# Chain attention: weights, running maxima and the lane iota used directly from one PSUM bank, with the SBUF copies dropped

A Trainium2 kernel in raw Bass, reviewed for correctness before it was run.

## The reference

~~~python
import numpy as np
import jax
import jax.numpy as jnp
def _softmax(x, axis=-1):
    return jax.nn.softmax(x, axis=axis)
def _gelu(x):
    return jax.nn.gelu(x, approximate=True)
def _silu(x):
    return jax.nn.silu(x)
def _sigmoid(x):
    return jax.nn.sigmoid(x)
def _layernorm(x, axis=-1, eps=1e-05):
    m = jnp.mean(x, axis=axis, keepdims=True)
    v = jnp.var(x, axis=axis, keepdims=True)
    return (x - m) / jnp.sqrt(v + eps)
def _scatter_add(tgt, idx, src, axis=0):
    return tgt.at[idx].add(src)
def _segment_sum(src, seg, n):
    return jax.ops.segment_sum(src, seg, n)
kernel_name = 'mk_gnn_ffn_d1_gnn_r8_027913'
def setup_inputs(seed: int=0):
    np.random.seed(seed)
    _w = jnp.asarray
    def _rec_inputs():
        import jax
        import jax.numpy as jnp
        _gk = jax.random.key(seed)
        x = -0.0003713 + 1 * jax.random.normal(jax.random.fold_in(_gk, 1), (6250, 256), jnp.float32)
        src = jax.random.randint(jax.random.fold_in(_gk, 2), (100000,), 0, 6250, jnp.int32)
        dst = jnp.minimum((6250 * jax.random.uniform(jax.random.fold_in(_gk, 3), (100000,)) ** 2.0).astype(jnp.int32), 49999)
        _o = jnp.argsort(dst, stable=True)
        src = src[_o]
        dst = dst[_o]
        return (x, src, dst)
    x, src, dst = _rec_inputs()
    def _L0_gnn_setup():
        import jax, jax.numpy as jnp
        import numpy as np
        N_NODES = 6250
        N_EDGES = 100000
        IN_FEAT = 256
        OUT_FEAT = 64
        NHEAD = 4
        ALPHA = 0.2
        key = jax.random.key(seed)
        k_x, k_e, k_w, k_al, k_ar = jax.random.split(key, 5)
        x = jax.random.normal(k_x, (N_NODES, IN_FEAT), dtype=jnp.float32)
        edge = jax.random.randint(k_e, (2, N_EDGES), 0, N_NODES, dtype=jnp.int64)
        stdv_w = np.sqrt(6.0 / (IN_FEAT + OUT_FEAT * NHEAD))
        W = jax.random.uniform(k_w, (IN_FEAT, OUT_FEAT * NHEAD), minval=-stdv_w, maxval=stdv_w, dtype=jnp.float32)
        stdv_a = np.sqrt(6.0 / (NHEAD + OUT_FEAT))
        a_l = jax.random.uniform(k_al, (1, NHEAD, OUT_FEAT), minval=-stdv_a, maxval=stdv_a, dtype=jnp.float32)
        a_r = jax.random.uniform(k_ar, (1, NHEAD, OUT_FEAT), minval=-stdv_a, maxval=stdv_a, dtype=jnp.float32)
        return {'x': x, 'edge': edge, 'W': W, 'a_l': a_l, 'a_r': a_r}
    _L0_gnn_all = _L0_gnn_setup()
    _L0_gnn_in = {k: v for k, v in _L0_gnn_all.items() if k in ('W', 'a_l', 'a_r')}
    del _L0_gnn_all
    def _L0_ffn_setup():
        import jax, jax.numpy as jnp
        import numpy as np
        B, N, D = (16, 512, 256)
        NUM_EXPERTS, TOP_K, HEADS = (4, 2, 4)
        N_EDGES = 131072
        LN_EPS = 1e-05
        def _layernorm(x, g, b):
            mu = x.mean(-1, keepdims=True)
            var = ((x - mu) ** 2).mean(-1, keepdims=True)
            return (x - mu) * jax.lax.rsqrt(var + LN_EPS) * g + b
        def _forward(x, edge_index, W_gat, att_src, att_dst, b_gat, ln_gamma, ln_beta, W1, b1, W2, b2):
            Bc, Nc, Dc = x.shape
            M = Bc * Nc
            x_flat = x.reshape(M, Dc)
            h = (x_flat @ W_gat).reshape(M, HEADS, NUM_EXPERTS)
            loops = jnp.arange(M, dtype=edge_index.dtype)
            src = jnp.concatenate([edge_index[0], loops])
            dst = jnp.concatenate([edge_index[1], loops])
            a_src = (h * att_src).sum(-1)
            a_dst = (h * att_dst).sum(-1)
            e = jax.nn.leaky_relu(a_src[src] + a_dst[dst], negative_slope=0.2)
            e_max = jax.ops.segment_max(e, dst, num_segments=M)
            ee = jnp.exp(e - e_max[dst])
            denom = jax.ops.segment_sum(ee, dst, num_segments=M)
            alpha = ee / (denom[dst] + 1e-16)
            msg = h[src] * alpha[:, :, None]
            agg = jax.ops.segment_sum(msg, dst, num_segments=M).reshape(M, HEADS * NUM_EXPERTS) + b_gat
            scores = _layernorm(agg, ln_gamma, ln_beta).reshape(M, HEADS, NUM_EXPERTS).mean(1)
            scores = scores.reshape(Bc, Nc, NUM_EXPERTS)
            topk_s, topk_i = jax.lax.top_k(scores, TOP_K)
            w = jax.nn.softmax(topk_s, axis=-1)
            out = jnp.zeros_like(x)
            for ei in range(NUM_EXPERTS):
                g = jnp.where(topk_i == ei, w, 0.0).sum(-1)
                hh = jax.nn.gelu(x @ W1[ei] + b1[ei], approximate=False)
                out = out + g[..., None] * (hh @ W2[ei] + b2[ei])
            return out
        key = jax.random.key(seed)
        ks = jax.random.split(key, 8)
        s = 0.05
        return {'x': jax.random.normal(ks[0], (B, N, D), jnp.float32), 'W_gat': jax.random.normal(ks[1], (D, HEADS * NUM_EXPERTS), jnp.float32) * s, 'att_src': jax.random.normal(ks[2], (HEADS, NUM_EXPERTS), jnp.float32) * s, 'att_dst': jax.random.normal(ks[3], (HEADS, NUM_EXPERTS), jnp.float32) * s, 'b_gat': jnp.zeros((HEADS * NUM_EXPERTS,), jnp.float32), 'ln_gamma': jnp.ones((HEADS * NUM_EXPERTS,), jnp.float32), 'ln_beta': jnp.zeros((HEADS * NUM_EXPERTS,), jnp.float32), 'W1': jax.random.normal(ks[4], (NUM_EXPERTS, D, 2 * D), jnp.float32) * s, 'b1': jnp.zeros((NUM_EXPERTS, 2 * D), jnp.float32), 'W2': jax.random.normal(ks[5], (NUM_EXPERTS, 2 * D, D), jnp.float32) * s, 'b2': jnp.zeros((NUM_EXPERTS, D), jnp.float32), 'edge_index': jax.random.randint(ks[6], (2, N_EDGES), 0, B * N, jnp.int32)}
    _L0_ffn_all = _L0_ffn_setup()
    _L0_ffn_in = {k: v for k, v in _L0_ffn_all.items() if k in ('W_gat', 'att_src', 'att_dst', 'b_gat', 'ln_gamma', 'ln_beta', 'W1', 'b1', 'W2', 'b2', 'edge_index')}
    del _L0_ffn_all
    return {'x': x, 'src': src, 'dst': dst, 'L0_gnn_W': _L0_gnn_in['W'], 'L0_gnn_a_l': _L0_gnn_in['a_l'], 'L0_gnn_a_r': _L0_gnn_in['a_r'], 'L0_ffn_W_gat': _L0_ffn_in['W_gat'], 'L0_ffn_att_src': _L0_ffn_in['att_src'], 'L0_ffn_att_dst': _L0_ffn_in['att_dst'], 'L0_ffn_b_gat': _L0_ffn_in['b_gat'], 'L0_ffn_ln_gamma': _L0_ffn_in['ln_gamma'], 'L0_ffn_ln_beta': _L0_ffn_in['ln_beta'], 'L0_ffn_W1': _L0_ffn_in['W1'], 'L0_ffn_b1': _L0_ffn_in['b1'], 'L0_ffn_W2': _L0_ffn_in['W2'], 'L0_ffn_b2': _L0_ffn_in['b2'], 'L0_ffn_edge_index': _L0_ffn_in['edge_index']}
def reference(x, src, dst, L0_gnn_W, L0_gnn_a_l, L0_gnn_a_r, L0_ffn_W_gat, L0_ffn_att_src, L0_ffn_att_dst, L0_ffn_b_gat, L0_ffn_ln_gamma, L0_ffn_ln_beta, L0_ffn_W1, L0_ffn_b1, L0_ffn_W2, L0_ffn_b2, L0_ffn_edge_index):
    import jax
    import jax.numpy as jnp
    def _L0_gnn_ref(x, edge, W, a_l, a_r):
        import jax, jax.numpy as jnp
        import numpy as np
        N_NODES = 6250
        N_EDGES = 100000
        IN_FEAT = 256
        OUT_FEAT = 64
        NHEAD = 4
        ALPHA = 0.2
        N = x.shape[0]
        H, F = (a_l.shape[1], a_l.shape[2])
        h = (x @ W).reshape(N, H, F)
        h_l = (a_l * h).sum(-1)
        h_r = (a_r * h).sum(-1)
        row, col = (edge[0], edge[1])
        e = jax.nn.leaky_relu(h_l[row] + h_r[col], ALPHA)
        m = jax.lax.stop_gradient(jax.ops.segment_max(e, row, num_segments=N))
        ex = jnp.exp(e - m[row])
        denom = jax.ops.segment_sum(ex, row, num_segments=N)[row]
        att = ex / jnp.maximum(denom, jnp.asarray(1e-16, ex.dtype))
        msg = att[:, :, None] * h[col]
        out = jax.ops.segment_sum(msg, row, num_segments=N)
        return out.reshape(N, H * F)
    def _L0_ffn_ref(x, W_gat, att_src, att_dst, b_gat, ln_gamma, ln_beta, W1, b1, W2, b2, edge_index):
        import jax, jax.numpy as jnp
        import numpy as np
        B, N, D = (16, 512, 256)
        NUM_EXPERTS, TOP_K, HEADS = (4, 2, 4)
        N_EDGES = 131072
        LN_EPS = 1e-05
        def _layernorm(x, g, b):
            mu = x.mean(-1, keepdims=True)
            var = ((x - mu) ** 2).mean(-1, keepdims=True)
            return (x - mu) * jax.lax.rsqrt(var + LN_EPS) * g + b
        def _forward(x, edge_index, W_gat, att_src, att_dst, b_gat, ln_gamma, ln_beta, W1, b1, W2, b2):
            Bc, Nc, Dc = x.shape
            M = Bc * Nc
            x_flat = x.reshape(M, Dc)
            h = (x_flat @ W_gat).reshape(M, HEADS, NUM_EXPERTS)
            loops = jnp.arange(M, dtype=edge_index.dtype)
            src = jnp.concatenate([edge_index[0], loops])
            dst = jnp.concatenate([edge_index[1], loops])
            a_src = (h * att_src).sum(-1)
            a_dst = (h * att_dst).sum(-1)
            e = jax.nn.leaky_relu(a_src[src] + a_dst[dst], negative_slope=0.2)
            e_max = jax.ops.segment_max(e, dst, num_segments=M)
            ee = jnp.exp(e - e_max[dst])
            denom = jax.ops.segment_sum(ee, dst, num_segments=M)
            alpha = ee / (denom[dst] + 1e-16)
            msg = h[src] * alpha[:, :, None]
            agg = jax.ops.segment_sum(msg, dst, num_segments=M).reshape(M, HEADS * NUM_EXPERTS) + b_gat
            scores = _layernorm(agg, ln_gamma, ln_beta).reshape(M, HEADS, NUM_EXPERTS).mean(1)
            scores = scores.reshape(Bc, Nc, NUM_EXPERTS)
            topk_s, topk_i = jax.lax.top_k(scores, TOP_K)
            w = jax.nn.softmax(topk_s, axis=-1)
            out = jnp.zeros_like(x)
            for ei in range(NUM_EXPERTS):
                g = jnp.where(topk_i == ei, w, 0.0).sum(-1)
                hh = jax.nn.gelu(x @ W1[ei] + b1[ei], approximate=False)
                out = out + g[..., None] * (hh @ W2[ei] + b2[ei])
            return out
        return _forward(x, edge_index, W_gat, att_src, att_dst, b_gat, ln_gamma, ln_beta, W1, b1, W2, b2)
    edge_index = jnp.stack([src, dst])
    x = x + _L0_gnn_ref(_layernorm(x, axis=-1), edge_index, L0_gnn_W, L0_gnn_a_l, L0_gnn_a_r)
    x = x + _L0_ffn_ref(_layernorm(x, axis=-1)[None], L0_ffn_W_gat, L0_ffn_att_src, L0_ffn_att_dst, L0_ffn_b_gat, L0_ffn_ln_gamma, L0_ffn_ln_beta, L0_ffn_W1, L0_ffn_b1, L0_ffn_W2, L0_ffn_b2, L0_ffn_edge_index)[0]
    return x
_drawn_inputs = setup_inputs
def setup_inputs(seed=0):
    import zlib
    import numpy as np
    out = dict(_drawn_inputs(seed))
    spreads = {'L0_ffn_b_gat': (0.0, 0.1),
     'L0_ffn_ln_gamma': (1.0, 0.2),
     'L0_ffn_ln_beta': (0.0, 0.1),
     'L0_ffn_b1': (0.0, 0.1),
     'L0_ffn_b2': (0.0, 0.1)}
    factors = {}
    for name, (base, spread) in spreads.items():
        noise = np.random.default_rng([zlib.crc32(name.encode()), seed]).standard_normal(out[name].shape)
        drawn = base * np.exp(spread * noise) if base else spread * noise
        out[name] = jnp.asarray(drawn.astype(out[name].dtype))
    for name, factor in factors.items():
        out[name] = (out[name] * factor).astype(out[name].dtype)
    return out
~~~

## The kernel before

This version passed the check below.

Parts that the change does not touch are left out, as marked.

~~~python
import numpy as np
from contextlib import ExitStack
import concourse.bass as bass
from concourse import mybir
from concourse.alu_op_type import AluOpType as ALU
F32 = mybir.dt.float32
F16 = mybir.dt.float16
BF16 = mybir.dt.bfloat16
I32 = mybir.dt.int32
ACT = mybir.ActivationFunctionType
AX_X = mybir.AxisListType.X
P = 128
LANE_BITS = 7
HEADS = 4
UNIT2 = 64
BIG = 1e30
SLOPE = 0.2
TINY = 1e-16
EPS = 1e-5
ROW_BITS = 13
COL_BITS = 13
CODE_BASE = 0x3C000000
LAST_CODE = 2.0 - 2.0 ** -10
NOWHERE = 1 << 20
BATCH = 7
# ... lines 26 to 40 left out
class Semaphores:
    def __init__(self, nc):
        self.nc, self.held = nc, []
    def new(self, name):
        self.held.append(self.nc.alloc_semaphore(name))
# ... lines 46 to 50 left out
SLOT_BITS = 17
SLOTS = 1 << (SLOT_BITS - LANE_BITS)
# ... lines 53 to 56 left out
HOME, TURNED = range(0, SLOT_BITS - LANE_BITS), range(LANE_BITS, SLOT_BITS)
# ... lines 58 to 61 left out
def runs_of(bits, *layouts):
# ... lines 63 to 69 left out
    return out
def pairs(buf, offset, dims):
    whole = buf[:, :]
    return bass.AP(whole.tensor, whole.offset + offset, [list(whole.ap[0])] + [[s, n] for s, n in dims])
# ... lines 74 to 89 left out
SHORT, LONG = 9, SLOT_BITS - 9
class Sort:
    def __init__(self, nc, sems, q, ctx, tag, edges, key_dram, val_dram, n_nodes, c, psum):
        def sb(name, s, dt=F32):
            return ctx.enter_context(nc.sbuf_tensor(f"{tag}_{name}", s, dt))
# ... lines 95 to 143 left out
    def high_stages(self, v, k):
        n = k - SHORT - 1
        d, cur = k if k < SLOT_BITS else None, None
        for a in range(k - 1, LANE_BITS - 1, -1):
            to = (a + LANE_BITS + 1) % 2
            dst = topped(TURNED, k) if a > LANE_BITS else layout(*cut_bits(k), *kept_bits(k))
            if cur is None:
                src = layout(*kept_bits(k - 1), *cut_bits(k - 1)) if n else layout(*range(10, SLOT_BITS), 7, 8, 9)
                one, _, low, high = exchange_views(self.psum, src, self.buf[to], dst, a, d)
                two = pairs(self.half, 0, [list(x) for x in one.ap][1:])
                v.wait_ge(self.s_turned, 4 * n + 2)
                v.wait_ge(self.s_half, 3 * n + 1)
            else:
# ... lines 157 to 162 left out
    def low_stages(self, v, k):
        n = k - SHORT - 1
        d, lay, top = k if k < SLOT_BITS else None, layout(*range(LANE_BITS), *cut_bits(k)), cut_bits(k)[-1]
        for value in range(2):
            one, _, low, high = exchange_views(self.psum, lay, self.buf[0], lay, LANE_BITS - 1, d, (top, value))
            v.wait_ge(self.s_turned, 4 * n + 3 + value)
            v.wait_ge(self.s_half, 3 * n + 2 + value)
            self.exchange(v, one, turned_half(self.half, value * SLOTS // 4, one), low, high)
# ... lines 171 to 175 left out
    def copy_over(self, a, n):
        a.wait_ge(self.s_turned, n * 4 + 1)
        a.activation(self.half[:, :], self.psum[:, SLOTS // 2:SLOTS], ACT.Copy).then_inc(self.s_half, 1)
    def copy_back(self, a, n):
        for value in range(2):
            a.wait_ge(self.s_turned, n * 4 + (3 + value))
            bank = self.psum[:, value * SLOTS // 2:(value + 1) * SLOTS // 2].rearrange("p (c b i) -> p c b i", b=2, i=P // 2)
            a.activation(self.half[:, value * SLOTS // 4:(value + 1) * SLOTS // 4].rearrange("p (c i) -> p c i", i=P // 2),
                         bank[:, :, 1, :], ACT.Copy).then_inc(self.s_half, 1)
    def turn_over(self, pe, n):
        pe.wait_ge(self.s_over, n + 1)
        for at in range(8):
            e = (at + 4) % 8
            last = pe.transpose(self.psum[:, e * P:(e + 1) * P], self.buf[0][:, e * P:(e + 1) * P], self.c["ident"][:, :])
            if at % 4 == 3:
                last.then_inc(self.s_turned, 1)
    def turn_back(self, pe, n):
        pe.wait_ge(self.s_back, n + 1)
        for e in range(8):
            last = pe.transpose(self.psum[:, e * P:(e + 1) * P], pairs(self.buf[1], e, [(8, P)]), self.c["ident"][:, :])
            if e % 4 == 3:
                last.then_inc(self.s_turned, 1)
    def long_levels(self, v):
        for k in range(SHORT + 1, SLOT_BITS + 1):
# ... lines 200 to 209 left out
class RunIndex:
    def __init__(self, nc, ctx, tag, J, n_tiles):
        def sb(name, s, dt=F32):
            return ctx.enter_context(nc.sbuf_tensor(f"{tag}_{name}", s, dt))
        T = n_tiles
# ... lines 215 to 219 left out
class CountTiles:
    def __init__(self, nc, ctx, n_tiles, psum):
        def sb(name, s, dt=F32):
            return ctx.enter_context(nc.sbuf_tensor(f"count_{name}", s, dt))
        T = n_tiles
# ... lines 225 to 229 left out
class Counts:
    GROUP = 8
# ... lines 232 to 251 left out
    def hots(self, v, r, per_round, i):
# ... lines 253 to 257 left out
        v.tensor_tensor(t.hot_t[:, i % 4, :, :], t.tile16[:, at].unsqueeze(1).to_broadcast([P, t.T, G]),
                        c["each16"][:, 0:t.T, :], ALU.is_equal).then_inc(self.s_hot, 1)
    def positions(self, v, start_idx):
        t, T, q = self.t, self.t.T, self.q
# ... lines 262 to 297 left out
class Runs:
    def __init__(self, sems, q, tag, index, order, tiles, c):
        assert index.J == SLOTS and order.rows == P and order.cols == SLOTS
        self.index, self.J, self.q, self.c, self.code = index, index.J, q, c, order.out
# ... lines 302 to 337 left out
class Spread:
    def __init__(self, nc, sems, q, ctx, tag, runs, own, own_table):
        def sb(name, s, dt=F32):
            return ctx.enter_context(nc.sbuf_tensor(f"{tag}_{name}", s, dt))
        def sem(name):
            return sems.new(f"{tag}_{name}")
        J = runs.J
        self.runs, self.own, self.own_table, self.J, self.q = runs, own, own_table, J, q
        self.starts = nc.dram_tensor(f"{tag}_starts", [P * J, HEADS], F32, kind="Internal").ap()
# ... lines 347 to 380 left out
class Attend:
    RING = 3
    def __init__(self, nc, top, q, ctx, tag, runs, own_edge, carry, table, D, unit, dve_heads):
        def sb(name, s, dt=F32):
            return ctx.enter_context(nc.sbuf_tensor(f"{tag}_{name}", s, dt))
        def sem(name):
            return top.new(f"{tag}_{name}")
        J, U, W = runs.J, unit, D + 2 * HEADS
# ... lines 389 to 391 left out
        self.sums = nc.dram_tensor(f"{tag}_sums", [P * J, W], F32, kind="Internal").ap()
# ... lines 393 to 401 left out
    def gpsimd(self, g):
        U, TW = self.U, self.D + HEADS
# ... lines 404 to 411 left out
    def sync(self, sp):
        U = self.U
        sums = self.sums.rearrange("(p j) w -> p j w", p=P)
        for u in range(self.units):
            z = u % self.RING
            sp.wait_ge(self.s_scanned, u + 1)
            if self.dve_heads < HEADS:
                sp.wait_ge(self.s_high, u + 1)
            sp.dma_start(sums[:, u * U:(u + 1) * U, :], self.ring[z][:, :, :]).then_inc(self.s_stored[z], 16)
        for z in range(self.RING):
            sp.wait_ge(self.s_stored[z], 16 * len(range(z, self.units, self.RING)))
    def vector(self, v):
        U, D, F, W, runs = self.U, self.D, self.F, self.W, self.runs
# ... lines 425 to 429 left out
        for u in range(self.units):
# ... lines 431 to 454 left out
            if self.dve_heads == HEADS:
                q.step(v.tensor_copy(rows[:, :, D + HEADS:W], high[:, :, 1:U + 1].rearrange("p h u -> p u h")))
            v.wait_ge(self.s_exp, u + 1)
            weight, decay = self.factor[:, 0, :, :], self.factor[:, 1, :, :]
            n, step = self.dve_heads, max(1, 1024 // (self.dve_heads * F))
# ... lines 460 to 468 left out
            for f in range(D):
                if f == n * F:
                    v.wait_ge(self.s_msg, u + 1)
                q.step(v.tensor_tensor_scan(rows[:, :, f], decay[:, f // F, :], rows[:, :, f], self.carry[:, f:f + 1],
                                            ALU.mult, ALU.add))
# ... lines 474 to 478 left out
    def exponents(self, a, u):
        a.wait_ge(self.s_drop, u + 1)
        a.activation(self.factor[:, :, :, :], self.drop[:, :, :, :], ACT.Exp).then_inc(self.s_exp, 1)
    def scalar(self, a):
        U, D, F = self.U, self.D, self.F
        for u in range(self.units):
            rows, high = self.ring[u % self.RING], self.high[u % 2]
            self.exponents(a, u)
            a.activation(rows[:, :, D + HEADS:D + 2 * HEADS], high[:, :, 1:U + 1].rearrange("p h u -> p u h"),
                         ACT.Copy).then_inc(self.s_high, 1)
            a.wait_ge(self.s_exp, u + 1)
            for h in range(self.dve_heads, HEADS):
                for k in range(U):
                    last = a.activation(rows[:, k, h * F:(h + 1) * F], rows[:, k, h * F:(h + 1) * F], ACT.Copy,
                                        scale=self.factor[:, 0, h, k:k + 1])
            last.then_inc(self.s_msg, 1)
class Collect:
    SPACE = (3 + 4 * HEADS) * P
    def __init__(self, nc, top, q, ctx, tag, runs, att, acc, c, space, psum=None, stored=()):
        def sb(name, s, dt=F32):
            return ctx.enter_context(nc.sbuf_tensor(f"{tag}_{name}", s, dt))
        def sem(name):
            return top.new(f"{tag}_{name}")
        def ps(name):
            return ctx.enter_context(nc.psum_tensor(f"{tag}_{name}", [P, 512], F32))
        self.runs, self.att, self.acc, self.c, self.stored = runs, att, acc, c, stored
        W = att.W
# ... lines 506 to 519 left out
    def fix(self, g):
# ... lines 521 to 531 left out
        g.indirect_dma_start(att.sums, bass.IndirectOffsetOnAxis(ap=runs.fix_idx[:, 0:1], axis=0),
                             self.part[:, :], None, bounds_check=limit, oob_is_err=False).then_inc(self.s_put, 16)
        g.wait_ge(self.s_empty, 2)
        g.wait_ge(self.s_put, 16)
# ... lines 536 to 586 left out
    def scalar(self, a):
# ... lines 588 to 590 left out
        a.activation(self.shareT[:, :, :], self.ps_turn[:, 0:HEADS * P].rearrange("p (h q) -> p h q", h=HEADS), ACT.Copy)\
            .then_inc(self.s_turned, 1)
        a.wait_ge(self.s_two, 1)
        a.activation(self.scale[:, :, :], self.two[:, :, :], ACT.Exp).then_inc(self.s_scale, 1)
    def tensor(self, pe):
# ... lines 596 to 604 left out
        last.then_inc(self.s_turn, 1)
        pe.wait_ge(self.s_turned, 1)
        for h in range(HEADS):
            pe.matmul(self.ps_sum[:, h * F:(h + 1) * F], self.shareT[:, h, :], att.carry[:, h * F:(h + 1) * F],
# ... lines 609 to 612 left out
class Normalise:
    def tiles(self, nc, ctx, sems, tag, q, c, x_dram, w_dram, own_dram, far_dram, n_tiles):
        def sb(name, s, dt=F32):
            return ctx.enter_context(nc.sbuf_tensor(f"{tag}_{name}", s, dt))
        def sem(name):
            return sems.new(f"{tag}_{name}")
        T, D, DIM = n_tiles, w_dram.shape[1], x_dram.shape[1]
        K = DIM // P
# ... lines 621 to 706 left out
class First(Normalise):
    def __init__(self, nc, sems, q, ctx, c, x_dram, w_dram, own_dram, far_dram, own, table, own_table):
        sb, sem = self.tiles(nc, ctx, sems, "np1", q, c, x_dram, w_dram, own_dram, far_dram, own.shape[1])
        def ps(name):
            return ctx.enter_context(nc.psum_tensor(f"np1_{name}", [P, 512], F32))
# ... lines 712 to 715 left out
    def store(self, sp):
# ... lines 717 to 722 left out
        for z in range(2):
            sp.wait_ge(self.s_tab[z], 16 * len(range(z, self.batches, 2)))
        sp.wait_ge(self.s_own, 16)
    def scalar(self, a):
        K, TW = self.K, self.D + HEADS
# ... lines 728 to 733 left out
        def project(t):
# ... lines 735 to 738 left out
            a.activation(self.rows[:, g % 2, t % BATCH, :], self.psH[t % 2][:, 0:TW], ACT.Copy)
            a.activation(self.own[:, t, :], self.psH[t % 2][:, TW:TW + HEADS], ACT.Copy).then_inc(self.s_rows, 1)
        for t in range(self.T):
            if t % BATCH == 0:
# ... lines 743 to 752 left out
    def tensor(self, pe):
        W = self.D + 2 * HEADS
# ... lines 755 to 768 left out
class Middle(Normalise):
    def __init__(self, nc, sems, q, ctx, c, col, x_dram, x_mid, w_dram, own_dram, far_dram, xnT, rows, table, own_table):
        sb, sem = self.tiles(nc, ctx, sems, "mid", q, c, x_dram, w_dram, own_dram, far_dram, col.runs.T)
        def ps(name):
            return ctx.enter_context(nc.psum_tensor(f"mid_{name}", [P, 512], F32))
# ... lines 774 to 778 left out
    def store(self, sp):
        TW = self.D + HEADS
        def kept(g):
            at = slice(g * BATCH, (g + 1) * BATCH)
            sp.wait_ge(self.s_rows, g + 1)
            sp.dma_start(self.table.rearrange("(t p) d -> p t d", p=P)[:, at, :], self.rows[:, at, 0:TW]).then_inc(self.s_tab, 16)
            sp.dma_start(self.own_table.rearrange("(t p) h -> p t h", p=P)[:, at, :], self.rows[:, at, TW:TW + HEADS])\
                .then_inc(self.s_tab, 16)
# ... lines 787 to 816 left out
    def scalar(self, a):
        K, TW = self.K, self.D + HEADS
        def keep(t):
            a.wait_ge(self.s_pt, t + 1)
            a.activation(self.xnT[:, :, t * P:(t + 1) * P], self.psT[t % 2][:, 0:K * P].rearrange("p (k n) -> p k n", k=K),
                         ACT.Copy).then_inc(self.s_xnT, 1)
        def project(g):
            a.wait_ge(self.s_ph, g + 1)
# ... lines 825 to 838 left out
    def tensor(self, pe):
        K, W = self.K, self.D + 2 * HEADS
# ... lines 841 to 857 left out
class Experts:
    BT = 7
    def __init__(self, nc, ctx, xnT, w1_dram, b1_dram, w2_dram, n_tiles):
        E, DIM, HID = w1_dram.shape
# ... lines 862 to 865 left out
        def sb(name, s, dt=F32):
            return ctx.enter_context(nc.sbuf_tensor(f"ffn_{name}", s, dt))
        def sem(name):
            return ctx.enter_context(nc.semaphore(f"ffn_{name}"))
# ... lines 870 to 872 left out
        self.products = nc.dram_tensor("products", [E, n_tiles * P, DIM], F32, kind="Internal").ap()
        self.psH = [ctx.enter_context(nc.psum_tensor(f"ffn_psH{i}", [P, 2, 512], F32)) for i in range(2)]
        self.psY = [ctx.enter_context(nc.psum_tensor(f"ffn_psY{i}", [P, 512], F32)) for i in range(4)]
        self.s_w, self.s_h, self.s_hid, self.s_y, self.s_prod = sem("w"), sem("h"), sem("hid_made"), sem("y"), sem("prod")
        self.s_kept = [sem("kept0"), sem("kept1")]
    def sync(self, sp):
        E, K = self.E, self.K
# ... lines 880 to 953 left out
class Mix:
    def __init__(self, nc, ctx, c, gate, products, b2_dram, x_dram, out_dram):
# ... lines 956 to 959 left out
        def sb(name, s, dt=F32):
            return ctx.enter_context(nc.sbuf_tensor(f"mix_{name}", s, dt))
        def sem(name):
            return ctx.enter_context(nc.semaphore(f"mix_{name}"))
# ... lines 964 to 967 left out
        self.psG = [ctx.enter_context(nc.psum_tensor(f"mix_psG{i}", [P, 512], F32)) for i in range(2)]
        self.psT = [ctx.enter_context(nc.psum_tensor(f"mix_psT{i}", [P, 512], F32)) for i in range(2)]
# ... lines 970 to 973 left out
    def sync(self, sp):
        B, T, N = self.B, self.T, self.N
# ... lines 976 to 985 left out
    def scalar(self, a):
        for t in range(self.T):
            a.wait_ge(self.s_turn, t + 1)
            if t >= 2:
                a.wait_ge(self.s_bias, t - 1)
            a.activation(self.gateT[:, t % 2, :], self.psT[t % 2][0:self.E, 0:P], ACT.Copy).then_inc(self.s_gateT, 1)
        B, T, N = self.B, self.T, self.N
        full = N // P
        for i in range(T // B):
            a.wait_ge(self.s_v, (i + 1) * B * self.PER)
            lo, hi = i * B, min((i + 1) * B, full)
            a.dma_start(self.out_dram[lo * P:hi * P, :].rearrange("(t p) d -> p t d", p=P), self.x[:, lo:hi, :])\
                .then_inc(self.s_out, 16)
        if full < T:
            a.dma_start(self.out_dram[full * P:N, :], self.x[0:N - full * P, full, :]).then_inc(self.s_out, 16)
        a.wait_ge(self.s_out, 16 * (T // B + (full < T)))
    def tensor(self, pe):
        pe.wait_ge(self.s_b2, 16)
# ... lines 1004 to 1014 left out
    def vector(self, v):
        B, E = self.B, self.E
# ... lines 1017 to 1039 left out
LIVE = P - 1
SHORT_ROUNDS, TURNING = 1, 4
GROUPS = 3
WIDE = 33
CHAINS = GROUPS * WIDE
UNIT_STEPS = 30
class ChainIndex:
    def __init__(self, nc, ctx, tag, edges, n_tiles, kept):
        def sb(name, s, dt=F32):
            return ctx.enter_context(nc.sbuf_tensor(f"{tag}_{name}", s, dt))
# ... lines 1050 to 1053 left out
        M, T = self.M, n_tiles
# ... lines 1055 to 1058 left out
class ChainRuns:
    def __init__(self, nc, sems, q, ctx, tag, index, flat, tiles, att, own, own_table, starts, c):
# ... lines 1061 to 1081 left out
        self.row0 = ctx.enter_context(nc.sbuf_tensor(f"{tag}_row0", [WIDE, GROUPS, HEADS], F32))
        self.div = [ctx.enter_context(nc.sbuf_tensor(f"{tag}_div{i}", [P, x.T], F32)) for i in range(4)]
        self.div_i = ctx.enter_context(nc.sbuf_tensor(f"{tag}_div_i", [P, x.T], I32))
        self.units = nc.dram_tensor(f"{tag}_own_units", [K, GROUPS, WIDE, LIVE * HEADS], F32, kind="Internal").ap()
# ... lines 1086 to 1125 left out
    COUNT_ROUNDS = 5
    def vector(self, v):
        x, q, c, counts = self.index, self.q, self.c, self.counts
        M, K = x.M, x.steps
# ... lines 1130 to 1187 left out
        q.wait()
        do(v.tensor_scalar(chain, chain, x.first_row[0:CHAINS, 0:1], None, ALU.is_equal))
        whole, rest, quotient, step = [t[0:CHAINS, 0:1] for t in self.div]
        do(v.tensor_reduce(whole, chain, AX_X, ALU.add))
# ... lines 1192 to 1210 left out
    def fill_runs(self, v):
        x, q = self.index, self.q
        v.wait_ge(self.s_row0, 16 * GROUPS)
        v.wait_ge(self.s_seed, 16 * GROUPS)
# ... lines 1215 to 1223 left out
    def turn_index(self, pe, which, rows):
        x, ident = self.index, self.c["ident"]
        half = x.chunks // 2
        for k in range(x.steps):
# ... lines 1228 to 1232 left out
    def tensor(self, pe):
        counts = self.counts
        pe.wait_ge(self.s_colf, 1)
        self.turn_index(pe, 0, self.colf.rearrange("p g (k l) -> p g k l", k=self.index.steps))
        counts.begin_counts(pe)
        per_round = self.J // counts.GROUP // self.COUNT_ROUNDS
# ... lines 1239 to 1244 left out
class ChainAttend:
    SUB, NSUB = 11, 3
    def __init__(self, nc, top, q, ctx, tag, index, carry, table, D, c):
        def sb(name, s, dt=F32):
            return ctx.enter_context(nc.sbuf_tensor(f"{tag}_{name}", s, dt))
        def sem(name):
            return top.new(f"{tag}_{name}")
        x, W = index, D + 2 * HEADS
        self.index, self.carry, self.table, self.c, self.q = index, carry, table, c, q
        self.D, self.W, self.F, self.TW = D, W, D // HEADS, D + HEADS
        assert self.SUB * self.NSUB == WIDE
        self.sums = nc.dram_tensor(f"{tag}_sums", [x.rows, W], F32, kind="Internal").ap()
        self.ring = [sb(f"ring{z}", [P, WIDE, W]) for z in range(GROUPS)]
        self.idx = sb("idx", [P, GROUPS, WIDE], I32)
        self.own = [sb(f"own{z}", [WIDE, LIVE, HEADS]) for z in range(GROUPS)]
        self.score, self.high = sb("score", [WIDE, HEADS, LIVE]), sb("high", [WIDE, HEADS, LIVE])
        self.ends = sb("ends", [WIDE, LIVE])
        self.held = sb("held", [WIDE, GROUPS, HEADS])
        self.drop, self.both = sb("drop", [WIDE, HEADS, P]), sb("both", [WIDE, 2 * HEADS, P])
        self.turned = [sb(f"turned{z}", [P, 2 * HEADS, WIDE]) for z in range(GROUPS)]
        self.hot = sb("hot", [P, self.NSUB, self.SUB, P])
        self.psE = ctx.enter_context(nc.psum_tensor(f"{tag}_psE", [P, HEADS, P], F32))
        self.psW = ctx.enter_context(nc.psum_tensor(f"{tag}_psW", [P, 512], F32))
        self.psS = [ctx.enter_context(nc.psum_tensor(f"{tag}_psS{i}", [P, 2, 512], F32)) for i in range(2)]
        self.pairs = [(a, min(a + 2, self.SUB)) for a in range(0, self.SUB, 2)]
        self.s_rows = [sem(f"rows{z}") for z in range(GROUPS)]
        self.s_stored = [sem(f"stored{z}") for z in range(GROUPS)]
        self.s_tail = [sem(f"tail{z}") for z in range(GROUPS)]
        self.s_own = [sem(f"own{z}") for z in range(GROUPS)]
        self.s_idx, self.s_e, self.s_taken, self.s_drop = sem("idx"), sem("e"), sem("taken"), sem("drop")
        self.s_exp, self.s_back, self.s_turned, self.s_msg = sem("exp"), sem("back"), sem("turned"), sem("msg")
        self.s_sum, self.s_out, self.s_carry = sem("sum"), sem("out"), sem("carry_in")
        self.s_pad_pe, self.s_pad_pool = sem("pad_pe"), sem("pad_pool")
    def gather(self, g, n, z):
        g.wait_ge(self.s_stored[z], n(16, 16))
        g.sem_inc(self.s_pad_pool, 1)
        g.tensor_copy(self.idx[:, z, :], self.index.col[:, bass.ds(n(CHAINS, z * WIDE), WIDE)]).then_inc(self.s_idx, 1)
        g.wait_ge(self.s_idx, n(GROUPS, z + 1))
        g.sem_inc(self.s_pad_pool, 1)
        for k in range(WIDE):
            g.indirect_dma_start(self.ring[z][:, k, 0:self.TW], None, self.table,
                                 bass.IndirectOffsetOnAxis(ap=self.idx[:, z, k:k + 1], axis=0)).then_inc(self.s_rows[z], 16)
    def sync(self, sp, own_units):
        x, K, TW = self.index, self.index.steps, self.TW
        sums = self.sums.rearrange("(l c) w -> l c w", l=P)
        pairs_per_unit = self.NSUB * len(self.pairs)
        for z in range(GROUPS):
            sp.dma_start(self.own[z][:, :, :].rearrange("p l h -> p (l h)"), own_units[0, z, :, :]).then_inc(self.s_own[z], 16)
        def unit(r, z, first, more):
            if not first:
                sp.wait_ge(self.s_rows[z], r * (16 * WIDE) + 16 * WIDE)
                sp.wait_ge(self.s_stored[z], r * 16 + 16)
                sp.dma_start(self.ring[z][LIVE:P, :, 0:TW],
                             sums[LIVE - 1:LIVE, bass.ds(r * CHAINS + (z * WIDE - CHAINS), WIDE), 0:TW])\
                    .then_inc(self.s_tail[z], 16)
            sp.wait_ge(self.s_out, r * (GROUPS * (pairs_per_unit + 1)) + ((z + 1) * (pairs_per_unit + 1) + 2))
            sp.dma_start(sums[:, bass.ds(r * CHAINS + z * WIDE, WIDE), :], self.ring[z][:, :, :])\
                .then_inc(self.s_stored[z], 16)
            if more:
# ... lines 1304 to 1318 left out
    def begin_tensor(self, pe):
        pe.sem_inc(self.s_sum, self.NSUB * len(self.pairs))
    def turn_scores(self, pe, n, z):
        rows, D, ident = self.ring[z], self.D, self.c["ident"]
        pe.wait_ge(self.s_rows[z], n(16 * WIDE, 16 * WIDE))
        pe.wait_ge(self.s_taken, n(GROUPS, z + 1))
        pe.sem_inc(self.s_pad_pe, 1)
        for h in range(HEADS):
            last = pe.transpose(self.psE[0:WIDE, h, 0:LIVE], rows[0:LIVE, :, D + h], ident[0:LIVE, 0:LIVE])
        last.then_inc(self.s_e, 1)
        pe.wait_ge(self.s_exp, n(GROUPS, z + 1))
        pe.wait_ge(self.s_turned, n(GROUPS, z + 1))
        pe.sem_inc(self.s_pad_pe, 1)
        for k in range(2 * HEADS):
            last = pe.transpose(self.psW[:, k * WIDE:(k + 1) * WIDE], self.both[:, k, :], ident[0:WIDE, 0:WIDE])
        last.then_inc(self.s_back, 1)
    def add_runs(self, pe, n, z):
        rows, TW, NP = self.ring[z], self.TW, len(self.pairs)
        per = self.NSUB * NP
        for b in range(self.NSUB):
            pe.wait_ge(self.s_msg, n(GROUPS * self.NSUB, z * self.NSUB + b + 1))
            for i, (lo, hi) in enumerate(self.pairs):
                at = (z * self.NSUB + b) * NP + i
                pe.wait_ge(self.s_out, n(GROUPS * (per + 1), at + 2 + (at - 2) // per))
                for k in range(lo, hi):
                    last = pe.matmul(self.psS[at % 2][:, k - lo, 0:TW], self.hot[:, b, k, :],
                                     rows[:, b * self.SUB + k, 0:TW], start=True, stop=True)
                last.then_inc(self.s_sum, 1)
    def begin_scalar(self, a):
        a.sem_inc(self.s_out, 2)
        a.sem_inc(self.s_turned, 1)
    def weigh(self, a, n, z):
        TW, W = self.TW, self.W
        a.wait_ge(self.s_drop, n(GROUPS, z + 1))
        a.activation(self.both[:, 0:HEADS, :], self.drop[:, :, :], ACT.Exp).then_inc(self.s_exp, 1)
        a.wait_ge(self.s_back, n(GROUPS, z + 1))
        a.activation(self.turned[z][:, :, :], self.psW[:, 0:2 * HEADS * WIDE].rearrange("p (n u) -> p n u", u=WIDE),
                     ACT.Copy).then_inc(self.s_turned, 1)
        a.wait_ge(self.s_turned, n(GROUPS, z + 2))
        a.activation(self.ring[z][:, :, TW:W], self.turned[z][:, HEADS:2 * HEADS, :].rearrange("p h u -> p u h"), ACT.Copy)\
            .then_inc(self.s_out, 1)
    def take_sums(self, a, n, z):
        rows, TW, NP = self.ring[z], self.TW, len(self.pairs)
        per = self.NSUB * NP
        for b in range(self.NSUB):
            for i, (lo, hi) in enumerate(self.pairs):
                at = (z * self.NSUB + b) * NP + i
                a.wait_ge(self.s_sum, n(GROUPS * per, at + 1 + per))
                a.activation(rows[:, b * self.SUB + lo:b * self.SUB + hi, 0:TW], self.psS[at % 2][:, 0:hi - lo, 0:TW],
                             ACT.Copy).then_inc(self.s_out, 1)
    def free_slots(self, v):
        for z in range(GROUPS - 1):
            v.sem_inc(self.s_stored[z], 16)
    def begin_vector(self, v):
        q = self.q
        q.eng = v
        for z in range(GROUPS):
            v.sem_inc(self.s_tail[z], 16)
        q.step(v.memset(self.held[:, :, :], -BIG))
        q.step(v.memset(self.carry[:, :], 0.0))
        q.step(v.memset(self.both[:, :, :], 0.0))
        q.wait()
        v.sem_inc(self.s_taken, 1)
    def one_hots(self, v, n, z):
        x, SUB, NP, c, q = self.index, self.SUB, len(self.pairs), self.c, self.q
        for b in range(self.NSUB):
            v.wait_ge(self.s_sum, n(GROUPS * self.NSUB * NP, (z * self.NSUB + b + 1) * NP))
            q.step(v.tensor_tensor(self.hot[:, b, :, :],
                                   x.end_lane[:, bass.ds(n(CHAINS, z * WIDE + b * SUB), SUB)].unsqueeze(2)
                                   .to_broadcast([P, SUB, P]),
                                   c["iota16"][:, :].unsqueeze(1).to_broadcast([P, SUB, P]), ALU.is_equal))
    def scores(self, v, n, z):
        x, D, TW, q = self.index, self.D, self.TW, self.q
        rows = self.ring[z]
        def backwards(ap):
            return bass.AP(ap.tensor, ap.offset + LIVE - 1, [list(ap.ap[0]), [-1, LIVE]])
        new = x.newrun[:, z, bass.ds(n(LIVE, 0), LIVE)]
        v.wait_ge(self.s_own[z], n(16, 16))
        v.wait_ge(self.s_e, n(GROUPS, z + 1))
        v.tensor_tensor(self.score[:, :, :], self.own[z][:, :, :].rearrange("p l h -> p h l"), self.psE[0:WIDE, :, 0:LIVE], ALU.add)\
# ... lines 1399 to 1401 left out
        q.step(v.scalar_tensor_tensor(out=self.score[:, :, :], in0=self.score[:, :, :], scalar=SLOPE,
                                      in1=self.score[:, :, :], op0=ALU.mult, op1=ALU.max))
        q.step(v.memset(rows[0:LIVE, :, D:TW], 1.0))
        q.wait()
        for h in range(HEADS):
# ... lines 1407 to 1412 left out
        q.step(v.tensor_tensor(self.held[:, z, :], self.held[:, z, :],
                               new[:, 0:1].to_broadcast([WIDE, HEADS]), ALU.add))
        q.wait()
        q.step(v.tensor_tensor(self.drop[:, :, 0:LIVE], self.score[:, :, :], self.both[:, HEADS:2 * HEADS, 0:LIVE],
                               ALU.subtract))
        q.step(v.tensor_tensor(self.drop[:, :, LIVE], self.held[:, z, :], self.both[:, HEADS:2 * HEADS, 0],
                               ALU.subtract))
        q.wait()
        q.step(v.tensor_copy(self.held[:, z, :], self.high[:, :, LIVE - 1]))
        v.sem_inc(self.s_drop, 1)
    def weigh_rows(self, v, n, z):
        D, F, TW, SUB, q = self.D, self.F, self.TW, self.SUB, self.q
        rows = self.ring[z]
        v.wait_ge(self.s_turned, n(GROUPS, z + 2))
        v.wait_ge(self.s_tail[z], n(16, 16))
        for b in range(self.NSUB):
            for lo, hi in ((0, 4), (4, 8), (8, SUB)):
                lo, hi = b * SUB + lo, b * SUB + hi
                part = rows[:, lo:hi, 0:D].rearrange("p u (h f) -> p u h f", h=HEADS)
                q.step(v.tensor_tensor(part, part, self.turned[z][:, 0:HEADS, lo:hi].rearrange("p h u -> p u h")
                                       .unsqueeze(3).to_broadcast([P, hi - lo, HEADS, F]), ALU.mult))
            lo, hi = b * SUB, (b + 1) * SUB
            q.step(v.tensor_tensor(rows[:, lo:hi, D:TW], rows[:, lo:hi, D:TW],
                                   self.turned[z][:, 0:HEADS, lo:hi].rearrange("p h u -> p u h"), ALU.mult))
            q.wait()
            v.sem_inc(self.s_msg, 1)
def counter(r, first):
    return lambda per, more: r * per + (first * per + more)
def make_constants(nc, ctx):
    def sb(name, s, dt=F32):
        return ctx.enter_context(nc.sbuf_tensor(f"const_{name}", s, dt))
    c = {"iota16": sb("iota16", [P, P], F16), "each16": sb("each16", [P, P, 8], F16), "part_id": sb("part_id", [P, 1]), "ones": sb("ones", [P, P]),
         "before": sb("before", [P, P]), "after": sb("after", [P, P]), "ident": sb("ident", [P, P])}
    s_made = ctx.enter_context(nc.semaphore("constants_made"))
    with nc.Block() as block:
        @block.gpsimd
        def _(g):
            q = Steps(g, s_made)
            q.step(g.iota(c["iota16"][:, :], [[1, P]], base=0, channel_multiplier=0,
                          allow_small_or_imprecise_dtypes=True))
            q.step(g.iota(c["each16"][:, :, :], [[1, P], [0, 8]], base=0, channel_multiplier=0,
                          allow_small_or_imprecise_dtypes=True))
            q.step(g.iota(c["part_id"][:, :], [[0, 1]], base=0, channel_multiplier=1,
                          allow_small_or_imprecise_dtypes=True))
            q.step(g.memset(c["ones"][:, :], 1.0))
            q.wait()
            for name, sign, op in (("before", 1, ALU.is_gt), ("after", -1, ALU.is_gt), ("ident", 1, ALU.is_equal)):
                q.step(g.affine_select(out=c[name][:, :], in_=c["ones"][:, :], pattern=[[sign, P]], compare_op=op,
                                       fill=0.0, base=0, channel_multiplier=-sign))
            q.wait()
    return c
def make_gates(nc, acc, self_rows, own, bias_dram, gamma_dram, beta_dram, gate):
    T = acc.shape[1]
    E = gate.shape[2]
    W = HEADS * E
    with ExitStack() as ctx:
        def sb(name, s, dt=F32):
            return ctx.enter_context(nc.sbuf_tensor(f"gate_{name}", s, dt))
# ... lines 1471 to 1480 left out
        top = sb("top", [P, T])
        weight = sb("weight", [P, T, E])
        total = sb("total", [P, T])
        self_w, final_m = sb("self_w", [P, 2, T, HEADS]), sb("final_m", [P, T, HEADS])
        own_part = sb("own_part", [P, T, W])
        s_drop, s_self = [ctx.enter_context(nc.semaphore(f"gate_s{n}")) for n in ("drop", "self")]
        s_load, s_v, s_var, s_std, s_top, s_exp = [ctx.enter_context(nc.semaphore(f"gate_s{n}"))
                                                   for n in ("load", "v", "var", "std", "top", "exp")]
        block = ctx.enter_context(nc.Block())
        @block.sync
# ... lines 1491 to 1494 left out
        def _(a):
# ... lines 1496 to 1499 left out
            a.wait_ge(s_top, 1)
            a.activation(weight[:, :, :], weight[:, :, :], ACT.Exp).then_inc(s_exp, 1)
        @block.vector
        def _(v):
# ... lines 1504 to 1507 left out
            def wide(row):
                return row.unsqueeze(1).to_broadcast([P, T, W])
            far, high, den = self_rows[:, :, W:W + HEADS], acc[:, :, W + HEADS:W + 2 * HEADS], acc[:, :, W:W + HEADS]
            do(v.tensor_tensor(self_w[:, 1, :, :], own[:, :, :], far, ALU.add))
# ... lines 1512 to 1520 left out
            def spread(factor):
                return factor.unsqueeze(3).to_broadcast([P, T, HEADS, E])
            do(v.tensor_tensor(by_head(own_part[:, :, :]), by_head(self_rows[:, :, 0:W]), spread(self_w[:, 1, :, :]),
                               ALU.mult))
# ... lines 1525 to 1534 left out
            do(v.tensor_scalar(mean[:, :], mean[:, :], 1.0 / W, None, ALU.mult))
            do(v.tensor_tensor(agg[:, :, :], agg[:, :, :], mean[:, :].unsqueeze(2).to_broadcast([P, T, W]),
                               ALU.subtract))
            do(v.tensor_tensor(square[:, :, :], agg[:, :, :], agg[:, :, :], ALU.mult))
# ... lines 1539 to 1542 left out
            do(v.reciprocal(var[:, :], std[:, :]))
            do(v.tensor_tensor(agg[:, :, :], agg[:, :, :], var[:, :].unsqueeze(2).to_broadcast([P, T, W]), ALU.mult))
            do(v.tensor_tensor(agg[:, :, :], agg[:, :, :], wide(affine[:, 1, :]), ALU.mult))
            do(v.tensor_tensor(agg[:, :, :], agg[:, :, :], wide(affine[:, 2, :]), ALU.add))
# ... lines 1547 to 1560 left out
            v.sem_inc(s_top, 1)
            v.wait_ge(s_exp, 1)
            do(v.tensor_tensor(weight[:, :, :], weight[:, :, :], rank[:, :, :], ALU.mult))
            do(v.tensor_reduce(total[:, :], weight[:, :, :], AX_X, ALU.add))
# ... lines 1565 to 1567 left out
def gnn_moe_kernel(nc, x_dram, src, dst, W, a_l, a_r, W_gat, att_src, att_dst, b_gat, ln_gamma, ln_beta, W1, b1, W2,
                   b2, edge_index, out_dram):
    N, DIM = x_dram.shape
    T = -(-N // P)
# ... lines 1572 to 1575 left out
    table1 = nc.dram_tensor("table1", [T * P, TW1], F32, kind="Internal").ap()
    table2 = nc.dram_tensor("table2", [T * P, TW2], F32, kind="Internal").ap()
    own_table1 = nc.dram_tensor("own_table1", [T * P, HEADS], F32, kind="Internal").ap()
    own_table2 = nc.dram_tensor("own_table2", [T * P, HEADS], F32, kind="Internal").ap()
    with ExitStack() as ctx:
        def sb(name, s, dt=F32, where=ctx):
            return where.enter_context(nc.sbuf_tensor(name, s, dt))
        c = make_constants(nc, ctx)
        q = Steps(None, ctx.enter_context(nc.semaphore("vector_steps")))
# ... lines 1585 to 1590 left out
        turned = early.enter_context(nc.psum_tensor("turned", [P, SLOTS], F32))
# ... lines 1592 to 1595 left out
        flat = nc.dram_tensor("e1_flat", [P * SLOTS], F32, kind="Internal").ap()
        starts1 = nc.dram_tensor("e1_starts", [P * 800, HEADS], F32, kind="Internal").ap()
# ... lines 1598 to 1764 left out
        x1 = nc.dram_tensor("x_mid", [T * P, DIM], F32, kind="Internal").ap()
# ... lines 1766 to 1858 left out
def kernel(**inputs):
# ... lines 1860 to 1867 left out
    for name in names:
# ... lines 1869 to 1872 left out
        args.append(nc.dram_tensor(f"in_{name}", a.shape, mybir.dt.from_np(a.dtype), kind="ExternalInput").ap())
    out = nc.dram_tensor("out_x", arrays["in_x"].shape, F32, kind="ExternalOutput").ap()
# ... lines 1875 to 1877 left out
~~~

## The change

Each unit of the chain attention transposes eight [33, 128] blocks into `psW`. ScalarE used to copy them into `turned[z]` in SBUF before VectorE and ScalarE used them. This version drops that copy: VectorE multiplies rows by `self.weight` read straight from `psW`, and ScalarE copies `self.highest` from `psW` into the ring. The lane iota is also placed once in spare columns of the same bank, so the one-hot compare takes only one operand from SBUF. The chain from transposes to weighting becomes one hop shorter, and three SBUF buffers go away.

~~~diff
--- before.py
+++ after.py
@@ -1260,20 +1260,22 @@
         self.score, self.high = sb("score", [WIDE, HEADS, LIVE]), sb("high", [WIDE, HEADS, LIVE])
         self.ends = sb("ends", [WIDE, LIVE])
         self.held = sb("held", [WIDE, GROUPS, HEADS])
         self.drop, self.both = sb("drop", [WIDE, HEADS, P]), sb("both", [WIDE, 2 * HEADS, P])
-        self.turned = [sb(f"turned{z}", [P, 2 * HEADS, WIDE]) for z in range(GROUPS)]
         self.hot = sb("hot", [P, self.NSUB, self.SUB, P])
         self.psE = ctx.enter_context(nc.psum_tensor(f"{tag}_psE", [P, HEADS, P], F32))
         self.psW = ctx.enter_context(nc.psum_tensor(f"{tag}_psW", [P, 512], F32))
+        self.weight = self.psW[:, 0:HEADS * WIDE].rearrange("p (h u) -> p u h", u=WIDE)
+        self.highest = self.psW[:, HEADS * WIDE:2 * HEADS * WIDE].rearrange("p (h u) -> p u h", u=WIDE)
+        self.iota = self.psW[:, 2 * HEADS * WIDE:2 * HEADS * WIDE + P]
         self.psS = [ctx.enter_context(nc.psum_tensor(f"{tag}_psS{i}", [P, 2, 512], F32)) for i in range(2)]
         self.pairs = [(a, min(a + 2, self.SUB)) for a in range(0, self.SUB, 2)]
         self.s_rows = [sem(f"rows{z}") for z in range(GROUPS)]
         self.s_stored = [sem(f"stored{z}") for z in range(GROUPS)]
         self.s_tail = [sem(f"tail{z}") for z in range(GROUPS)]
         self.s_own = [sem(f"own{z}") for z in range(GROUPS)]
         self.s_idx, self.s_e, self.s_taken, self.s_drop = sem("idx"), sem("e"), sem("taken"), sem("drop")
-        self.s_exp, self.s_back, self.s_turned, self.s_msg = sem("exp"), sem("back"), sem("turned"), sem("msg")
+        self.s_exp, self.s_back, self.s_iota, self.s_msg = sem("exp"), sem("back"), sem("iota"), sem("msg")
         self.s_sum, self.s_out, self.s_carry = sem("sum"), sem("out"), sem("carry_in")
         self.s_pad_pe, self.s_pad_pool = sem("pad_pe"), sem("pad_pool")
     def gather(self, g, n, z):
         g.wait_ge(self.s_stored[z], n(16, 16))
@@ -1326,9 +1328,8 @@
         for h in range(HEADS):
             last = pe.transpose(self.psE[0:WIDE, h, 0:LIVE], rows[0:LIVE, :, D + h], ident[0:LIVE, 0:LIVE])
         last.then_inc(self.s_e, 1)
         pe.wait_ge(self.s_exp, n(GROUPS, z + 1))
-        pe.wait_ge(self.s_turned, n(GROUPS, z + 1))
         pe.sem_inc(self.s_pad_pe, 1)
         for k in range(2 * HEADS):
             last = pe.transpose(self.psW[:, k * WIDE:(k + 1) * WIDE], self.both[:, k, :], ident[0:WIDE, 0:WIDE])
         last.then_inc(self.s_back, 1)
@@ -1345,19 +1346,15 @@
                                      rows[:, b * self.SUB + k, 0:TW], start=True, stop=True)
                 last.then_inc(self.s_sum, 1)
     def begin_scalar(self, a):
         a.sem_inc(self.s_out, 2)
-        a.sem_inc(self.s_turned, 1)
+        a.activation(self.iota, self.c["iota16"][:, :], ACT.Copy).then_inc(self.s_iota, 1)
     def weigh(self, a, n, z):
         TW, W = self.TW, self.W
         a.wait_ge(self.s_drop, n(GROUPS, z + 1))
         a.activation(self.both[:, 0:HEADS, :], self.drop[:, :, :], ACT.Exp).then_inc(self.s_exp, 1)
         a.wait_ge(self.s_back, n(GROUPS, z + 1))
-        a.activation(self.turned[z][:, :, :], self.psW[:, 0:2 * HEADS * WIDE].rearrange("p (n u) -> p n u", u=WIDE),
-                     ACT.Copy).then_inc(self.s_turned, 1)
-        a.wait_ge(self.s_turned, n(GROUPS, z + 2))
-        a.activation(self.ring[z][:, :, TW:W], self.turned[z][:, HEADS:2 * HEADS, :].rearrange("p h u -> p u h"), ACT.Copy)\
-            .then_inc(self.s_out, 1)
+        a.activation(self.ring[z][:, :, TW:W], self.highest, ACT.Copy).then_inc(self.s_out, 1)
     def take_sums(self, a, n, z):
         rows, TW, NP = self.ring[z], self.TW, len(self.pairs)
         per = self.NSUB * NP
         for b in range(self.NSUB):
@@ -1378,16 +1375,17 @@
         q.step(v.memset(self.carry[:, :], 0.0))
         q.step(v.memset(self.both[:, :, :], 0.0))
         q.wait()
         v.sem_inc(self.s_taken, 1)
+        v.wait_ge(self.s_iota, 1)
     def one_hots(self, v, n, z):
-        x, SUB, NP, c, q = self.index, self.SUB, len(self.pairs), self.c, self.q
+        x, SUB, NP, q = self.index, self.SUB, len(self.pairs), self.q
         for b in range(self.NSUB):
             v.wait_ge(self.s_sum, n(GROUPS * self.NSUB * NP, (z * self.NSUB + b + 1) * NP))
             q.step(v.tensor_tensor(self.hot[:, b, :, :],
                                    x.end_lane[:, bass.ds(n(CHAINS, z * WIDE + b * SUB), SUB)].unsqueeze(2)
                                    .to_broadcast([P, SUB, P]),
-                                   c["iota16"][:, :].unsqueeze(1).to_broadcast([P, SUB, P]), ALU.is_equal))
+                                   self.iota.unsqueeze(1).to_broadcast([P, SUB, P]), ALU.is_equal))
     def scores(self, v, n, z):
         x, D, TW, q = self.index, self.D, self.TW, self.q
         rows = self.ring[z]
         def backwards(ap):
@@ -1422,19 +1420,18 @@
         v.sem_inc(self.s_drop, 1)
     def weigh_rows(self, v, n, z):
         D, F, TW, SUB, q = self.D, self.F, self.TW, self.SUB, self.q
         rows = self.ring[z]
-        v.wait_ge(self.s_turned, n(GROUPS, z + 2))
+        v.wait_ge(self.s_back, n(GROUPS, z + 1))
         v.wait_ge(self.s_tail[z], n(16, 16))
         for b in range(self.NSUB):
             for lo, hi in ((0, 4), (4, 8), (8, SUB)):
                 lo, hi = b * SUB + lo, b * SUB + hi
                 part = rows[:, lo:hi, 0:D].rearrange("p u (h f) -> p u h f", h=HEADS)
-                q.step(v.tensor_tensor(part, part, self.turned[z][:, 0:HEADS, lo:hi].rearrange("p h u -> p u h")
-                                       .unsqueeze(3).to_broadcast([P, hi - lo, HEADS, F]), ALU.mult))
+                q.step(v.tensor_tensor(part, part, self.weight[:, lo:hi, :].unsqueeze(3)
+                                       .to_broadcast([P, hi - lo, HEADS, F]), ALU.mult))
             lo, hi = b * SUB, (b + 1) * SUB
-            q.step(v.tensor_tensor(rows[:, lo:hi, D:TW], rows[:, lo:hi, D:TW],
-                                   self.turned[z][:, 0:HEADS, lo:hi].rearrange("p h u -> p u h"), ALU.mult))
+            q.step(v.tensor_tensor(rows[:, lo:hi, D:TW], rows[:, lo:hi, D:TW], self.weight[:, lo:hi, :], ALU.mult))
             q.wait()
             v.sem_inc(self.s_msg, 1)
 def counter(r, first):
     return lambda per, more: r * per + (first * per + more)
~~~

## The check

The check is the build for the chip, then a run in the instruction-level simulator with its race detector on. The run must end, and the outputs must be finite and agree with the reference within bounds. The ways it can end:

A. it passes
B. a data race: two accesses to the same memory (SBUF, PSUM or DRAM) that nothing orders, a PSUM bank conflict among them
C. a semaphore race: a wait that different increments can meet, or an increment or clear that is not ordered with a wait and can change what the wait sees
D. deadlock or hang: instructions wait on each other for ever, whether the build finds the cycle, the simulator stops, or the run times out
E. NaN or inf turns up in an output or on the way
F. wrong values: finite, but they differ from the reference by more than the check allows
G. a read of memory that was never written or still holds another tile's data, or an access out of bounds
H. the build refuses the kernel: no space, an operand or instruction that the hardware rules do not allow, or a check of the builder such as low-precision accumulation
I. the chip stops the program with an error

## The review, before the run

**Layout.** `weight` is columns 0–131 of `psW`, `highest` is 132–263 and `iota` is 264–391. Together they fit in 512 fp32, which is exactly one bank on all 128 partitions. The strides match those of the old `turned` views. Each VectorE instruction has one PSUM input. The iota write is fp32, and 0..127 is exact from fp16. Numerics are unchanged.

**Iota surviving the transposes.** The transposes write columns 0–263 only. A first matmul clears written-bits over the bank, not data. The eight transposes into this bank already relied on that. Safe.

**Iota initialisation.** ScalarE writes it once with `.then_inc(self.s_iota, 1)`. VectorE waits `s_iota` ≥ 1 in `begin_vector`. PE's first `psW` transpose follows `s_exp`, hence `s_drop`, hence that wait. Safe, provided no hidden setup code uses `psW` as scratch.

**PE overwriting `psW` for unit m+1 against readers of unit m.**
- VectorE: `weigh_rows` ends in `q.wait()`. `s_drop` for m+1 comes later on VectorE and gates `s_exp`. Safe.
- ScalarE: `s_turned` is gone, but `add_runs(m)` still waits on `s_out`. With NP = 6 and per = 18, its last pair waits for 19m+19. That is 2 pads, m+1 `weigh` increments and 18m+16 takes, so the `highest` copy of unit m is included. Safe.

**PE transposes against the iota read.** These use different columns of the same bank. The call order is not shown. The per-`b` wait on `s_sum` only makes sense if `one_hots` runs before `scores`, because `s_e` follows all of the previous `add_runs`. In that order the `q.wait()` in `scores` completes the one-hots before `s_drop`, so PE is held off. If `one_hots` sat between `scores` and `weigh_rows`, PE would write the bank while VectorE reads it.

**ScalarE against VectorE on `psW`, the place that deserves the least trust.**
- ScalarE does `a.wait_ge(self.s_back, n(GROUPS, z + 1))` and then reads `self.highest`.
- VectorE does `v.wait_ge(self.s_back, n(GROUPS, z + 1))` and then reads `self.weight`.
- Both are released by the same PE increment and read the same bank on all 128 partitions.
- VectorE's other wait, `s_tail[z]`, belongs to a DMA and says nothing about ScalarE's copy.
- ScalarE's `s_out` increment is not awaited by VectorE before `weigh_rows`.
- ScalarE reads 132 elements per partition, and VectorE's first multiply covers 4·256 = 1024. The two streams can overlap in every unit.

The columns are disjoint and both accesses are reads, so byte-level race rules see nothing. The Trainium skill, "PSUM — Partial Sum Buffer", says that two different engines on one bank and quadrant at once collide, that this includes two reads at different columns, and that the readers mostly get wrong data.

In the old version only ScalarE read `psW`, and VectorE read SBUF. Where the sort lets both engines read a bank, VectorE waits on `s_half` first. The new code has no such wait. A bank-aware detector that counts reads would report this in the first unit. One that needs a write in the pair would not.

**Iota read against the `highest` read.** `one_hots(m+1)` waits for the first six pairs of `add_runs(m)`. The third of these already requires `weigh(m)` on `s_out`. Ordered.

**Other buffers.**
- `both`: VectorE rewrites it only after `s_back`, when PE has finished reading.
- `drop`: exp's read precedes `s_exp`, and `s_exp` precedes `s_back`. Safe.
- `ring[z]`: ScalarE's copy in `weigh` writes TW:W and VectorE writes below TW, which are disjoint. The store waits on `s_out`, whose counts are unchanged at 19 per unit.
- `hot`: unchanged.

**Semaphores and hang.** `s_back` gives one increment per unit, so m+1 is right for both waiters. Removing `s_turned` removes edges only, so no new cycle appears. A leftover hidden use of `turned` or `s_turned` would stop the build, but this is unlikely.

Chances: A 0.40, B 0.50, C 0.02, D 0.02, E 0.01, F 0.02, G 0.01, H 0.02, I 0.00.
Forecast: B.

## The result

The version failed with a data race.

~~~text
PsumBankConflict: PSUM bank conflict (core 0): DVE READ(at1_psW) and the earlier Activation READ(at1_psW) both use PSUM bank 3, partitions 0-31, and nothing orders them: the earlier instruction is Activation instruction #230 and engine DVE is only synchronized with Activation instructions through #229. Two engines may not access one 2048-byte PSUM bank within the same 32-partition quadrant at the same time, reads included and whether or not their bytes overlap (here partitions 0-127 on Activation and 0-127 on DVE): the bank is one single-ported RAM per partition and the hardware does not arbitrate. On trn2 the NEFF runs to completion and NRT reports TRAINIUM_NC_ERROR_TYPE_PSUM_COLLISION (NRT_EXEC_COMPLETED_WITH_ERR, code 1004), a colliding read can return corrupted data and a colliding Activation or DVE write is mostly dropped; measured for every pairing of a PE write, an Activation read or write and a DVE read or write in one block, clean across quadrants and across banks. Order the two with a semaphore wait, or put them on different banks. (neuron-cc's scheduler fences such pairs, in a pass concourse does not run; Tile serializes the accesses to each PSUM bank.)
Prior Instruction I-4499 : ACT Activation wait:S[at1_back]>=1 out=[dt.float32@at1_ring0_set+260:[[8712, 128], [264, 33], [1, 4]]] in=[dt.float32@at1_psW_set+132:[[512, 128], [1, 33], [33, 4]], 0, 1, 0] func=ActivationFunctionType.Copy  update:S[at1_out]++1
Current Instruction I-5693 : DVE TensorTensor wait:S[at1_tail0]>=16 out=[dt.float32@at1_ring0_set:[[8712, 128], [264, 4], [1, 256]]] in=[dt.float32@at1_ring0_set:[[8712, 128], [264, 4], [1, 256]], dt.float32@at1_psW_set:[[512, 128], [1, 4], [33, 4], [0, 64]]] op=AluOpType.mult  update:S[vector_steps]++1
~~~

## The repair

A later version passed the same check. Against the failing version:

~~~diff
--- before.py
+++ after.py
@@ -1415,19 +1415,20 @@
                                ALU.subtract))
         q.step(v.tensor_tensor(self.drop[:, :, LIVE], self.held[:, z, :], self.both[:, HEADS:2 * HEADS, 0],
                                ALU.subtract))
         q.wait()
         q.step(v.tensor_copy(self.held[:, z, :], self.high[:, :, LIVE - 1]))
         v.sem_inc(self.s_drop, 1)
     def weigh_rows(self, v, n, z):
         D, F, TW, SUB, q = self.D, self.F, self.TW, self.SUB, self.q
         rows = self.ring[z]
-        v.wait_ge(self.s_back, n(GROUPS, z + 1))
+        per = self.NSUB * len(self.pairs)
+        v.wait_ge(self.s_out, n(GROUPS * (per + 1), z * (per + 1) + 3))
         v.wait_ge(self.s_tail[z], n(16, 16))
         for b in range(self.NSUB):
             for lo, hi in ((0, 4), (4, 8), (8, SUB)):
                 lo, hi = b * SUB + lo, b * SUB + hi
                 part = rows[:, lo:hi, 0:D].rearrange("p u (h f) -> p u h f", h=HEADS)
                 q.step(v.tensor_tensor(part, part, self.weight[:, lo:hi, :].unsqueeze(3)
                                        .to_broadcast([P, hi - lo, HEADS, F]), ALU.mult))
             lo, hi = b * SUB, (b + 1) * SUB
             q.step(v.tensor_tensor(rows[:, lo:hi, D:TW], rows[:, lo:hi, D:TW], self.weight[:, lo:hi, :], ALU.mult))
~~~

## Why

The fault is an unordered pair of reads of one PSUM bank by two engines.

**The two readers.** In `weigh`, ScalarE does `a.wait_ge(self.s_back, n(GROUPS, z + 1))` and then copies `self.highest`, columns 132–263 of `psW`, into the ring. In `weigh_rows`, VectorE does `v.wait_ge(self.s_back, n(GROUPS, z + 1))` and then multiplies by `self.weight`, columns 0–131 of the same tensor. `psW` is 512 fp32 wide, so it is one 2048-byte bank, and both reads span all 128 partitions. PE's single increment of `s_back` releases both engines, and neither waits for the other.

**The message.** It matches the first unit:
- The ScalarE instruction waits `at1_back>=1` and writes `at1_ring0` at offset 260, which is `self.ring[z][:, :, TW:W]`. It reads `psW` at offset 132.
- The VectorE instruction reads `psW` from offset 0 with counts 4, 4 and 64. That is the first multiply, with lo, hi = 0, 4.
- VectorE is "only synchronized with Activation instructions through #229", and the copy is #230. `weigh` issues the `Exp` just before the copy, and VectorE learns of that `Exp` through `s_exp`, PE and `s_back`. So #229 is most likely that `Exp`; its text is not printed.

VectorE's other wait, `s_tail[z]`, comes from a DMA, or from a VectorE increment at the start. It gives no news of ScalarE's copy. The columns are disjoint and nothing is written, but the rule goes by bank and quadrant, "reads included and whether or not their bytes overlap".

**Why the version before was clean.** ScalarE alone read `psW`, and VectorE read `turned[z]` in SBUF after `v.wait_ge(self.s_turned, n(GROUPS, z + 2))`. The change turned VectorE into a second reader of the bank. It also replaced a wait on ScalarE by a wait on PE.

**The repair.** VectorE's wait becomes `v.wait_ge(self.s_out, n(GROUPS * (per + 1), z * (per + 1) + 3))`. Here per = 3·6 = 18. Counting units from 0 as m, the threshold is 19m + 3.

`s_out` starts with 2 from `begin_scalar`. Each unit then adds 1 in `weigh` and 18 in `take_sums`. So 19m + 3 is exactly the increment carried by the `highest` copy of unit m. The 18 increments of unit m's `take_sums` cannot stand in for it, because they need `s_msg`, which VectorE raises only later in `weigh_rows`.

The increment sits on the copy itself, so VectorE's first read of `self.weight` in the unit starts after ScalarE's read has ended. This cures the conflict rather than silencing the check.

Dropping the `s_back` wait loses nothing, because the copy waits on `s_back` itself. The new wait closes no cycle with `weigh`: VectorE raises `s_drop` at the end of `scores`, and the waits in `weigh` are on that and on PE's transposes, not on unit m's `weigh_rows`. The takes that the threshold also counts are those of earlier units, whose `s_msg` VectorE has already raised. The line `per = self.NSUB * len(self.pairs)` only supplies the count. The iota in `psW` and the removal of `turned` stay as they were, so neither had to be undone to clear this report.

**Not settled.** The detector reports a missing order, so the run does not show that the two reads coincided in time. The failing run names only the first unit. Later units have the same waits by the code, but no message about them is shown.

## On a chip

Harm is to be expected on a chip whenever the two reads overlap in time. The Trainium skill's page "PSUM — Partial Sum Buffer" reports that a ScalarE read against a VectorE read on one bank and quadrant, disjoint columns included, raises the collision error with status 1004 and mostly returns wrong data. This rests on that page and the tool message; the kernel was not run on a chip.

## The review in hindsight

The review named the cause and the letter. The deciding step was to put the two waits side by side, "Both are released by the same PE increment and read the same bank on all 128 partitions", and then to rule out `s_tail[z]` and `s_out` as other sources of order. It did not stop at the columns being disjoint or at both accesses being reads. It also found the contrast inside the kernel, where the sort's VectorE waits on `s_half` before reading a bank that ScalarE also reads.

Its count of `s_out` (2 pads, then 19 per unit) is the same arithmetic that the repair's threshold of 19m + 3 uses.

The 0.40 left on a pass hung on whether the detector counts two reads as a conflict. The review left this open with "One that needs a write in the pair would not." The message closes it: reads count. No step of the review is contradicted by the run.

## What to carry to other kernels

When a change drops an SBUF copy and lets a second engine read PSUM directly, list every engine that touches the bank, not only the bytes it touches. Two engines released by the same producer's semaphore are ordered by it after the producer but not against each other, and two engines' unordered reads at disjoint columns of one bank and quadrant still conflict. Make one engine wait on an increment attached to the other's read, and count that increment exactly, or put the two reads in different banks; then check the bank's other accesses, the next unit's included, in the same way.
